# A change to a kernel

A Trainium2 kernel in raw Bass. Each change is traced through the code before it is run; then its result is given, and at the end why.

## The inputs

From the reference program:

~~~python
kernel_name = 'mk_adj_preln_d4_adj_r2_f394b6'
~~~

The reference program's inputs, by name, type and shape:

~~~text
x: float32 [32, 256, 128]
adj: int32 [32, 256, 256]
L0_gnn_W_msg: float32 [128, 128]
L0_gnn_W_upd: float32 [128, 128]
L0_gnn_bias: float32 [128]
L1_gnn_W: float32 [128, 128]
L1_gnn_b: float32 [128]
L1_gnn_a: float32 [64, 1]
L2_gnn_W1: float32 [64, 128]
L2_gnn_b1: float32 [64]
L2_gnn_g1: float32 [64]
L2_gnn_be1: float32 [64]
L2_gnn_W2: float32 [1, 64]
L2_gnn_b2: float32 [1]
L2_gnn_Wg: float32 [128, 128]
L2_gnn_bg: float32 [128]
L2_gnn_gg: float32 [128]
L2_gnn_beg: float32 [128]
L2_gnn_Wt: float32 [128, 256]
L2_gnn_bt: float32 [128]
~~~

## The kernel

This version passes the check below. Parts that the changes do not touch are left out, as marked.

~~~python
from contextlib import ExitStack
import concourse.bass as bass
from concourse import mybir
F32 = mybir.dt.float32
BF16 = mybir.dt.bfloat16
I32 = mybir.dt.int32
ALU = mybir.AluOpType
ACT = mybir.ActivationFunctionType
AX_X = mybir.AxisListType.X
P = 128
B = 32
N = 256
F = 128
T = N // P
HEADS = 4
HD = F // HEADS
MID = 64
HALF = N // 2
GROUPS = 4
ROWS = P // GROUPS
STEPS = ROWS // 2
CHUNK = GROUPS * T * HALF
WRAP = N + HALF
RING = 4
PAIR_BANKS = 4
NEG = -9.0e15
EPS = 1e-5
SCORE_SCALE = float(F) ** -0.5
KEPT = STEPS // 2
MADE = STEPS - KEPT
KEPT_SLOTS = 2
SQ_LAG = 3
KEEP_LAG = 3
LINEAR_LAG = 4
PAIRS = float(B * N * N)
BOUNCE_AT = 2
S_OUT_AT, EXP_AT, YG_OUT_AT = 1, 10, 6
FULL_AT, TR_AT, YT_AT, YG_AT = 6, 12, 14, 4
MASK_AT, NORM_AT, TRC_AT, YTC_AT, BY_AT = 11, 14, 1, 5, 10
def wait(eng, sem, count):
    if not isinstance(count, int) or count > 0:
        eng.wait_ge(sem, count)
def sweep(eng, depth, body):
    first = depth + 2 + depth % 2
    for n in range(first):
        body(n, n % 2)
    with eng.Fori(first // 2, B // 2) as pair:
        body(pair * 2, 0)
        body(pair * 2 + 1, 1)
    for n in range(B, B + depth):
        body(n, n % 2)
def is_kept(k):
    return k % 2 == 0
def has(b):
    return not isinstance(b, int) or 0 <= b < B
def build(nc, x, adj, w_msg, w_upd, bias0, w_l1, b_l1, a_l1, w1, b1, g1, be1, w2, b2, wg, bg, gg, beg, wt, bt, out):
    skew = nc.dram_tensor("skew", (T, P, N), F32, kind="Internal")
    kept = nc.dram_tensor("kept", (B * KEPT, P, CHUNK), F32, kind="Internal")
    with ExitStack() as ctx:
        def sb(name, shape, dt=F32):
            return ctx.enter_context(nc.sbuf_tensor(name, shape, dt))
        def sem(name):
            return ctx.enter_context(nc.semaphore(name))
        XR = sb("XR", [P, B * N])
        MN = sb("MN", [P, B * T * N], BF16)
        HT3 = sb("HT3", [P, B * WRAP])
        YG = sb("YG", [P, B * N])
        H = sb("H", [P, 2, T, F])
        HT = sb("HT", [P, 2, N])
        D = sb("D", [P, RING, 2, CHUNK])
        L = sb("L", [P, 2, CHUNK])
        K = sb("K", [P, KEPT_SLOTS, CHUNK])
        AJ = D[:, 0, 0, :].bitcast(I32).rearrange("p (s n) -> p s n", s=2)
        A01 = D[:, 0, 1, :].rearrange("p (s n) -> p s n", s=2)
        ZM = D[:, 1, 0, 0:2 * T * (F + 1)].rearrange("p (s t f) -> p s t f", s=2, t=T)
        ZU = D[:, 1, 1, 0:2 * T * F].rearrange("p (s n) -> p s n", s=2)
        PR = D[:, 0:2, :, :]
        PTA = D[:, 2:4, :, :]
        V = L[:, 0, 0:2 * T * HEADS * (HD + 1)].rearrange("p (s t h d) -> p s t h d", s=2, t=T, h=HEADS)
        TMP = L[:, 1, 0:N]
        EI = L[:, 1, N:N + 2 * T * HEADS].rearrange("p (s t h) -> p s t h", s=2, t=T)
        WJ = YG[:, 0:HEADS * P].rearrange("p (h i) -> p h i", h=HEADS)
        WV = YG[:, 1024:1024 + F + HEADS]
        BV = YG[0:1, 1280:1280 + F + HEADS]
        WM = YG[:, 2048:2048 + 2 * F].rearrange("p (h d) -> p h d", d=HD)
        W01 = YG[:, 2304:2304 + 2 * F]
        B0 = YG[:, 2560:2560 + F]
        WL1 = WV[:, 0:F]
        BL1 = YG[:, 2816:2816 + F]
        AB = YG[:, 2944:2944 + 2 * HD]
        WGN = YG[:, 3008:3008 + F]
        WTN = YG[:, 3136:3136 + 2 * F]
        SD = YG[:, 5120:5120 + B * STEPS]
        SQ = YG[:, 6144:6144 + B * STEPS]
        SM = sb("SM", [P, 1, T * N])
        PT = sb("PT", [P, 1, T * N])
        SM3 = D[:, 0, 0, :].rearrange("p (s n) -> p s n", s=2)
        OUT = D[:, 1, 0, 0:2 * N].rearrange("p (s n) -> p s n", s=2)
        PT3 = D[:, 0, 1, :].rearrange("p (s n) -> p s n", s=2)
        SS = HT[:, 0, :]
        YT = HT[:, 1, :]
        STATS = sb("STATS", [P, B * T * 8])
        ST = STATS[:, 0:B * T * 6]
        MS = STATS[:, B * T * 6:B * T * 7]
        VB = STATS[:, B * T * 7:B * T * 8]
        U = STATS[:, :].rearrange("p (t j) -> p t j", t=T)
        VA = HT[:, 0, 0:B * T]
        RSTD = sb("RSTD", [P, B * T])
        NBIAS = sb("NBIAS", [P, B * T])
        BY = sb("BY", [P, B * 6])
        MV = sb("MV", [P, 4])
        small = sb("small", [P, 64])
        mx = sb("mx", [P, 2, 8])
        rs = sb("rs", [P, 2, 8])
        ident = sb("ident", [P, P])
        eye0 = H[:, 1, 0, :]
        fold = YG[:, 7168:7168 + P]
        ones = sb("ones", [P, P])
        WA = sb("WA", [P, 2 * HEADS])
        CE = sb("CE", [P, 2 * HEADS])
        W1N = YG[0:MID, 7424:7424 + F]
        W1T = sb("W1T", [P, 2 * MID])
        PC = sb("PC", [P, 16])
        W2P = sb("W2P", [P, 2 * ROWS])
        VP = sb("VP", [P, 2 * ROWS])
        WGT = sb("WGT", [P, F])
        WTT = sb("WTT", [P, 2, F])
        BTR = sb("BTR", [1, F])
        PSUM = ctx.enter_context(nc.psum_tensor("PSUM", [P, 4096], F32))
        PW = [PSUM[:, i * 1024:(i + 1) * 1024] for i in range(PAIR_BANKS)]
        PS = [PSUM[:, i * 512:(i + 1) * 512] for i in (6, 7)]
        B1, G1, BE1, W2C, B2C = (PC[:, i:i + 1] for i in range(5))
        BG, GG, BEG = (PC[:, i:i + 1] for i in range(5, 8))
        SCALE1, SHIFT1, C0, SC0 = (PC[:, i:i + 1] for i in range(8, 12))
        SCALEY, SHIFTY = PC[:, 12:13], PC[:, 13:14]
        SLIN = PC[:, 14:15]
        def xr(b, t=None):
            return XR[:, bass.ds(b * N, N)] if t is None else XR[:, bass.ds(b * N + t * F, F)]
        def mn(b, t=None):
            return MN[:, bass.ds(b * T * N, T * N)] if t is None else MN[:, bass.ds(b * T * N + t * N, N)]
        X_LOADS = 4
        x_loaded = [sem(f"x_loaded{i}") for i in range(X_LOADS)]
        par_loaded = sem("par_loaded")
        adj_loaded = [sem(f"adj_loaded{i}") for i in range(2)]
        const_made = sem("const_made")
        prep_pe = sem("prep_pe")
        prep_v = sem("prep_v")
        vchain = sem("vchain")
        vstep = sem("vstep")
        astep = sem("astep")
        pstep = sem("pstep")
        ln_ready = sem("ln_ready")
        sd_ready = sem("sd_ready")
        sd_root = sem("sd_root")
        names = ["h", "t", "ht"]
        R = {}
        for lay in ("0", "1", "2", "3"):
            for nme in names:
                R[nme + lay] = sem(f"{nme}_ready{lay}")
        z0 = sem("z0_ready"); zm0 = sem("zm0_ready"); zu0 = sem("zu0_ready"); a01_ready = sem("a01_ready")
        agg0 = sem("agg0_ready"); deg0 = sem("deg0"); rdeg0 = sem("rdeg0"); o0 = sem("o0"); xr0 = sem("xr0"); st0 = sem("st0")
        ve1 = sem("ve1_ready"); v1 = sem("v1_ready"); ej1 = sem("ej1_ready"); ei1 = sem("ei1_ready"); zmask1 = sem("zmask1"); zl1 = sem("zl1"); mx1 = sem("mx1")
        p1 = sem("p1_ready"); pt1 = sem("pt1_ready"); ptc1 = sem("ptc1_ready"); o1 = sem("o1_ready")
        r1 = sem("r1"); n1 = sem("n1"); xr1 = sem("xr1"); st1 = sem("st1")
        ht3 = sem("ht3")
        diff_a = sem("diff_a"); abs_a = sem("abs_a"); pair_a = sem("pair_a")
        sq_a = sem("sq_a"); out_a = sem("out_a"); stored_a = [sem(f"stored_a{i}") for i in range(2)]; back_b = [sem(f"back_b{i}") for i in range(KEPT_SLOTS)]
        consts_b = sem("consts_b")
        diff_b = sem("diff_b"); abs_b = sem("abs_b"); pair_b = sem("pair_b"); relu_b = [sem("kept_relu_b"), sem("made_relu_b")]; lin_b = sem("lin_b"); direct_b = sem("direct_b"); score_b = sem("score_b")
        s_out = sem("s_out"); skewed = sem("skewed"); zeroed = sem("zeroed"); u_in = sem("u_in")
        full_b = sem("full_b"); mask_b = sem("mask_b"); max_b = sem("max_b"); exp_b = sem("exp_b"); rec_b = sem("rec_b")
        norm_b = sem("norm_b"); tr_b = sem("tr_b"); trc_b = sem("trc_b"); h_b = sem("h_b"); yt_b = sem("yt_b"); ytc_b = sem("ytc_b")
        yg_b = sem("yg_b"); ygs_b = sem("ygs_b"); by_b = sem("by_b")
        bn_y = sem("bn_y"); yl1 = sem("yl1"); yl2 = sem("yl2"); hx = sem("hx"); o2 = sem("o2"); xr2 = sem("xr2"); st2 = sem("st2")
        g3 = sem("g3"); m3 = sem("m3"); mx3 = sem("mx3"); ms3 = sem("ms3"); e3 = sem("e3"); tr3 = sem("tr3"); pt3 = sem("pt3"); hc3 = sem("hc3"); av3 = sem("av3")
        rc3 = sem("rc3"); fin3 = sem("fin3"); stored = [sem(f"stored{i}") for i in range(2)]
        block = ctx.enter_context(nc.Block())
        params = [
            (W01[:, 0:F], w_msg), (W01[:, F:2 * F], w_upd), (WL1[:, :], w_l1),
            (B0[:, :], bias0.rearrange("(a f) -> a f", a=1).broadcast_to([P, F])),
            (BL1[:, :], b_l1.rearrange("(a f) -> a f", a=1).broadcast_to([P, F])),
            (AB[:, :], a_l1.rearrange("d a -> a d").broadcast_to([P, 2 * HD])),
            (W1N[:, :], w1), (WGN[:, :], wg), (WTN[:, :], wt),
            (BTR[:, :], bt.rearrange("(a f) -> a f", a=1)),
            (B2C, b2.rearrange("(a f) -> a f", a=1).broadcast_to([P, 1])),
            (BG, bg.rearrange("(p a) -> p a", a=1)), (GG, gg.rearrange("(p a) -> p a", a=1)),
            (BEG, beg.rearrange("(p a) -> p a", a=1)),
        ]
        for half in range(2):
            rows = slice(half * MID, (half + 1) * MID)
            params += [(PC[rows, 0:1], b1.rearrange("(p a) -> p a", a=1)),
                       (PC[rows, 1:2], g1.rearrange("(p a) -> p a", a=1)),
                       (PC[rows, 2:3], be1.rearrange("(p a) -> p a", a=1)),
                       (PC[rows, 3:4], w2.rearrange("a p -> p a"))]
        @block.sync
        def _(sp):
            per = B // X_LOADS
            for i in range(X_LOADS):
                src = x[i * per:(i + 1) * per].rearrange("b (t p) f -> p (b t) f", p=P)
                dst = XR[:, i * per * N:(i + 1) * per * N].rearrange("p (g f) -> p g f", f=F)
                sp.dma_start(dst, src).then_inc(x_loaded[i], 16)
                if i == 0:
                    for dst, src in params:
                        with nc.allow_non_contiguous_dma(reason="a few parameters"):
                            sp.dma_start(dst, src).then_inc(par_loaded, 16)
            def known(value):
                return value if isinstance(value, int) else sp.snap(value)
            def load_adj(b, s):
                start, used = known(b * (N * N)), known(b - 1)
                wait(sp, a01_ready, used)
                sp.dma_start(AJ[:, s, :].rearrange("p (t j) -> p t j", t=T),
                             bass.AP(adj.tensor, start, [[N, P], [P * N, T], [1, N]])).then_inc(adj_loaded[s], 16)
            for b in range(2):
                load_adj(b, b)
            with sp.Fori(1, B // 2) as pair:
                load_adj(pair * 2, 0)
                load_adj(pair * 2 + 1, 1)
            def keep(b):
                for m in range(KEPT):
                    start, ready = known(b * (KEPT * P * CHUNK)), known(b * KEPT + m + 1)
                    sp.wait_ge(out_a, ready)
                    sp.dma_start(bass.AP(kept, start + m * P * CHUNK, [[CHUNK, P], [1, CHUNK]]),
                                 L[:, m % 2, :]).then_inc(stored_a[m % 2], 16)
            with sp.Fori(0, B) as b:
                keep(b)
            for i in range(2):
                sp.wait_ge(stored_a[i], 16 * B * KEPT // 2)
            sp.wait_ge(zeroed, 1)
            sp.dma_start(skew[:, :, :].rearrange("t p j -> p t j"), U[:, :, :]).then_inc(skewed, 16)
            sp.wait_ge(skewed, 16)
            def back(b, m):
                start, used = known(b * (KEPT * P * CHUNK)), known(b * STEPS + 2 * (m - KEPT_SLOTS) + 1)
                wait(sp, score_b, used)
                sp.dma_start(K[:, m % KEPT_SLOTS, :],
                             bass.AP(kept, start + m * P * CHUNK, [[CHUNK, P], [1, CHUNK]])).then_inc(back_b[m % KEPT_SLOTS], 16)
            def bounce(b):
                sp.wait_ge(s_out, b + 1)
                sp.dma_start(bass.AP(skew, 1, [[N + 1, P], [1, HALF]]), SS[:, 0:HALF]).then_inc(skewed, 16)
                sp.dma_start(bass.AP(skew, P * N + 1, [[N + 1, P], [1, HALF - 1]]), SS[:, HALF + 1:N]).then_inc(skewed, 16)
                sp.wait_ge(skewed, b * 32 + 48)
                sp.dma_start(U[:, :, :], skew[:, :, :].rearrange("t p j -> p t j")).then_inc(u_in, 16)
            def second_pass(b):
                for m in range(KEPT):
                    back(b, m)
                    if m == BOUNCE_AT and has(b - 1):
                        bounce(b - 1)
# ... lines 247 to 250 left out
            def store(b, s):
                start, ready = known(b * (N * F)), known(b + 1)
                sp.wait_ge(fin3, ready)
                sp.dma_start(bass.AP(out.tensor, start, [[F, P], [P * F, T], [1, F]]),
                             OUT[:, s, :].rearrange("p (t f) -> p t f", t=T)).then_inc(stored[s], 16)
# ... lines 256 to 261 left out
        def _(pool):
            pool.memset(ident[:, :], 0.0).then_inc(const_made, 1)
            pool.memset(fold[:, :], 0.0).then_inc(const_made, 1)
            pool.wait_ge(const_made, 2)
            pool.affine_select(out=ident[:, :], in_=ident[:, :], compare_op=ALU.not_equal, fill=1.0,
                               base=0, pattern=[[-1, P]], channel_multiplier=1).then_inc(const_made, 1)
            for n, off in enumerate((0, MID, -MID)):
                pool.affine_select(out=fold[:, :], in_=fold[:, :], compare_op=ALU.not_equal, fill=1.0,
                                   base=off, pattern=[[-1, P]], channel_multiplier=1).then_inc(const_made, 1)
                pool.wait_ge(const_made, 4 + n)
            pool.memset(ones[:, :], 1.0).then_inc(const_made, 1)
        @block.scalar
        def _(act):
            def root(n):
                act.wait_ge(sd_ready, n)
                act.activation(VA, VA, ACT.Sqrt).then_inc(sd_root, 1)
            def normalised(b, s, free, ready):
                wait(act, *free)
                for t in range(T):
                    ins = act.activation(H[:, s, t, :], xr(b, t), ACT.Relu,
                                         bias=NBIAS[:, bass.ds(b * T + t, 1)], scale=RSTD[:, bass.ds(b * T + t, 1)])
                ins.then_inc(ready, 1)
# ... lines 284 to 313 left out
                def transposed_out(t):
                    if has(b):
                        act.wait_ge(pt1, b * T + t + 1)
                        wait(act, o1, b - 1)
                        act.activation(PTA[:, s, t, :], PW[2][:, :], ACT.Copy).then_inc(ptc1, 1)
# ... lines 319 to 342 left out
            def layer2(n, u):
                if has(n):
                    normalised(n, u, (R["t2"], n - 1), R["h2"])
            sweep(act, 0, layer2)
            def first_pass(b):
                for k in range(STEPS):
                    n = b * STEPS + k
                    act.wait_ge(diff_a, n + 1)
                    act.activation(D[:, k % RING, :, :], D[:, k % RING, :, :], ACT.Abs,
                                   accum_out=SD[:, bass.ds(n, 1)]).then_inc(abs_a, 1)
                    if k >= SQ_LAG:
                        squares(b, k - SQ_LAG)
                    elif has(b - 1):
                        squares(b - 1, k - SQ_LAG + STEPS)
            def squares(b, k):
                n = b * STEPS + k
                if is_kept(k):
                    act.wait_ge(out_a, b * KEPT + k // 2 + 1)
                else:
                    act.wait_ge(pair_a, n + 1)
                act.activation(PW[k % PAIR_BANKS], PW[k % PAIR_BANKS], ACT.Square,
                               accum_out=SQ[:, bass.ds(n, 1)]).then_inc(sq_a, 1)
# ... lines 365 to 372 left out
            def relus(b, k):
                if is_kept(k):
                    m = k // 2
                    wait(act, lin_b, b * KEPT + m)
                    act.wait_ge(back_b[m % KEPT_SLOTS], (b * (KEPT // KEPT_SLOTS) + m // KEPT_SLOTS + 1) * 16)
                    source = K[:, m % KEPT_SLOTS, :]
                else:
                    wait(act, score_b, b * STEPS + k - 1)
                    act.wait_ge(pair_b, b * MADE + k // 2 + 1)
                    source = PW[k // 2 % 2]
                act.activation(L[:, k % 2, :], source, ACT.Relu, bias=SHIFT1, scale=SCALE1).then_inc(relu_b[k % 2], 1)
# ... lines 384 to 397 left out
            def act_tail(b, k):
                if k == YG_OUT_AT and has(b - 1):
                    act.wait_ge(yg_b, b)
                    act.activation(YG[:, bass.ds((b - 1) * N, N)], PS[1][:, N:2 * N], ACT.Identity, bias=BG).then_inc(ygs_b, 1)
                if not has(b):
                    return
                if k == S_OUT_AT:
                    act.wait_ge(score_b, (b + 1) * STEPS)
                    wait(act, skewed, b * 32 + 16 if not isinstance(b, int) or b > 0 else 0)
                    act.activation(SS[:, :], PW[2][:, 0:N], ACT.Identity, bias=C0).then_inc(s_out, 1)
                if k == 6:
# ... lines 409 to 412 left out
                    ins.then_inc(h_b, 1)
                if k == EXP_AT:
                    act.wait_ge(max_b, b + 1)
                    for t in range(T):
# ... lines 417 to 429 left out
            def project(n, u):
                if has(n):
                    wait(act, yl2, n - 1)
                    act.activation(SM3[:, u, 0:N], YG[:, bass.ds(n * N, N)], ACT.Identity, bias=SHIFTY,
                                   scale=SCALEY).then_inc(yl1, 1)
                if has(n - 1):
                    wait(act, o2, n - 2)
                    act.activation(HT[:, 1 - u, :], HT3[:, bass.ds((n - 1) * WRAP, N)], ACT.Copy).then_inc(hx, 1)
# ... lines 438 to 463 left out
        def _(pe):
# ... lines 465 to 471 left out
            def transposes(b, s, bank, h_ready, t_ready):
                pe.wait_ge(h_ready, b + 1)
                for t in range(T):
                    ins = pe.transpose(bank[:, t * P:(t + 1) * P], H[:, s, t, :], ident[:, :])
                ins.then_inc(t_ready, 1)
# ... lines 477 to 529 left out
                def transposed_probabilities(t):
                    b = n - 4
                    if has(b):
                        pe.wait_ge(p1, b * T + t + 1)
                        wait(pe, ptc1, b * T + t)
                        for jt in range(T):
                            for h in range(HEADS):
                                ins = pe.transpose(PW[2][:, (jt * HEADS + h) * P:(jt * HEADS + h + 1) * P],
                                                   PR[:, u, t, h * N + jt * P:h * N + (jt + 1) * P], ident[:, :])
                        ins.then_inc(pt1, 1)
# ... lines 540 to 548 left out
            def layer2(n, u):
                if has(n):
                    wait(pe, ht3, n - 1)
                    transposes(n, u, PS[u], R["h2"], R["t2"])
            sweep(pe, 0, layer2)
            def pair_matmuls(d, channels):
                for c in range(2):
                    for half in range(2):
                        ins = pe.matmul(channels[half * MID:(half + 1) * MID, c * 512:(c + 1) * 512], W1T[:, 0:MID],
                                        d[:, half, c * 512:(c + 1) * 512], start=True, stop=True)
                return ins
            def first_pass(b):
                for k in range(STEPS):
                    n = b * STEPS + k
                    pe.wait_ge(abs_a, n + 1)
                    wait(pe, sq_a, n - PAIR_BANKS + 1)
                    pair_matmuls(D[:, k % RING, :, :], PW[k % PAIR_BANKS]).then_inc(pair_a, 1)
# ... lines 566 to 575 left out
            def score_matmuls(b, k):
                if is_kept(k):
                    pe.wait_ge(lin_b, b * KEPT + k // 2 + 1)
                else:
                    pe.wait_ge(relu_b[1], b * MADE + k // 2 + 1)
                at = ROWS - 1 - 2 * k
                rectified = K[:, k // 2 % KEPT_SLOTS, :] if is_kept(k) else L[:, 1, :]
                for g in range(GROUPS):
                    ins = pe.matmul(PW[2][g * ROWS:(g + 1) * ROWS, 0:N], W2P[:, at:at + ROWS],
                                    rectified[:, g * N:(g + 1) * N], start=False, stop=k == STEPS - 1)
                ins.then_inc(score_b, 1)
            def linear_matmuls(k):
                at = ROWS - 1 - 2 * k
                for half in range(2):
                    for g in range(GROUPS):
                        ins = pe.matmul(PW[2][g * ROWS:(g + 1) * ROWS, 0:N], VP[:, at - half:at - half + ROWS],
                                        D[:, k // 2 % RING, half, g * N:(g + 1) * N], start=k == 1 and half == 0,
                                        stop=False)
                ins.then_inc(direct_b, 1)
# ... lines 595 to 612 left out
            def pe_tail(b, k):
                if k == YG_AT and has(b - 1):
                    pe.wait_ge(ytc_b, b)
                    pe.matmul(PS[1][:, N:2 * N], WGT[:, :], YT[:, :], start=True, stop=True).then_inc(yg_b, 1)
                if not has(b):
                    return
                if k == FULL_AT:
                    pe.wait_ge(u_in, (b + 1) * 16)
                    wait(pe, mask_b, b)
# ... lines 622 to 629 left out
                    ins.then_inc(full_b, 1)
                if k == TR_AT:
                    pe.wait_ge(norm_b, b + 1)
                    wait(pe, ygs_b, b)
# ... lines 634 to 637 left out
                    ins.then_inc(tr_b, 1)
                if k == YT_AT:
                    pe.wait_ge(trc_b, b + 1)
                    pe.wait_ge(h_b, b + 1)
# ... lines 642 to 700 left out
        def _(dve):
            done = [0]
            def chain(ins):
                done[0] += 1
                ins.then_inc(own, 1)
                dve.wait_ge(own, done[0])
            own = vchain
            def ln_stats(b):
                for t in range(T):
                    ins = dve.bn_stats(ST[:, bass.ds((b * T + t) * 6, 6)], xr(b, t))
                return ins
            def ln_finish(n_root, n_ln):
                s = ST[:, :].rearrange("p (g k) -> p g k", k=6)
                chain(dve.tensor_tensor(MS[:, :], s[:, :, 1], s[:, :, 4], ALU.add))
                chain(dve.tensor_tensor(VB[:, :], s[:, :, 1], s[:, :, 4], ALU.subtract))
                chain(dve.tensor_tensor(VA, s[:, :, 2], s[:, :, 5], ALU.add))
                chain(dve.tensor_tensor(VB[:, :], VB[:, :], VB[:, :], ALU.mult))
                chain(dve.tensor_scalar(VA, VA, 1.0 / F, EPS, ALU.mult, ALU.add))
                dve.scalar_tensor_tensor(VA, VB[:, :], 0.25, VA, ALU.mult, ALU.add).then_inc(sd_ready, 1)
                dve.wait_ge(sd_root, n_root)
                chain(dve.reciprocal(RSTD[:, :], VA))
                dve.scalar_tensor_tensor(NBIAS[:, :], MS[:, :], -0.5, RSTD[:, :], ALU.mult, ALU.mult).then_inc(ln_ready, 1)
# ... lines 723 to 819 left out
            def layer2(n, u):
                if has(n):
                    dve.wait_ge(R["t2"], n + 1)
                    dve.tensor_copy(HT3[:, bass.ds(n * WRAP, N)], PS[u][:, 0:N])
                    dve.tensor_copy(HT3[:, bass.ds(n * WRAP + N, HALF)], PS[u][:, 0:HALF]).then_inc(ht3, 1)
            sweep(dve, 0, layer2)
            dve.wait_ge(ht3, B)
            def differences(b, k, slot, halves=(0, 1)):
                for half in halves:
                    at = b * WRAP + 2 * k + half
                    ahead = bass.AP(HT3, at + 1, [[B * WRAP, P], [ROWS, GROUPS], [P - 1, T], [1, HALF]])
                    here = bass.AP(HT3, at, [[B * WRAP, P], [ROWS, GROUPS], [P, T], [0, HALF]])
                    ins = dve.tensor_tensor(D[:, slot, half, :].rearrange("p (g t d) -> p g t d", g=GROUPS, t=T),
                                            ahead, here, ALU.subtract)
                return ins
            def take_out(b, k):
                if not is_kept(k):
                    return
                m = k // 2
                dve.wait_ge(pair_a, b * STEPS + k + 1)
                wait(dve, stored_a[m % 2], (b * (KEPT // 2) + m // 2) * 16)
                dve.tensor_copy(L[:, m % 2, :], PW[k % PAIR_BANKS]).then_inc(out_a, 1)
            def first_pass(b):
                for k in range(STEPS):
                    wait(dve, pair_a, b * STEPS + k - RING + 1)
                    differences(b, k, k % RING).then_inc(diff_a, 1)
                    if k >= KEEP_LAG:
                        take_out(b, k - KEEP_LAG)
                    elif has(b - 1):
                        take_out(b - 1, k - KEEP_LAG + STEPS)
# ... lines 850 to 888 left out
            def second_pass(b):
                for k in range(STEPS):
                    if not is_kept(k):
                        m = k // 2
                        wait(dve, direct_b, b * MADE + m - RING + 1)
                        differences(b, k, m % RING, [0])
                        if k > LINEAR_LAG:
                            linear(b, k - 1 - LINEAR_LAG)
                        elif has(b - 1):
                            linear(b - 1, k - 1 - LINEAR_LAG + STEPS)
                        differences(b, k, m % RING, [1]).then_inc(diff_b, 1)
                    dve_tail(b - 1, k)
            def linear(b, k):
                dve.wait_ge(relu_b[0], b * KEPT + k // 2 + 1)
                both = K[:, k // 2 % KEPT_SLOTS, :]
                dve.scalar_tensor_tensor(both, both, SLIN, L[:, 0, :], ALU.mult, ALU.add).then_inc(lin_b, 1)
            def dve_tail(b, k):
                if k == TRC_AT and has(b - 1):
                    dve.wait_ge(tr_b, b)
                    wait(dve, yt_b, b - 1)
                    dve.tensor_copy(PT[:, 0, :], PS[1][:, :]).then_inc(trc_b, 1)
                if k == YTC_AT and has(b - 1):
                    dve.wait_ge(yt_b, b)
                    wait(dve, yg_b, b - 1)
                    dve.tensor_copy(YT[:, :], PS[1][:, 0:N]).then_inc(ytc_b, 1)
                if k == BY_AT and has(b - 1):
                    dve.wait_ge(ygs_b, b)
                    dve.bn_stats(BY[:, bass.ds((b - 1) * 6, 6)], YG[:, bass.ds((b - 1) * N, N)]).then_inc(by_b, 1)
                if not has(b):
                    return
                if k == MASK_AT:
                    dve.wait_ge(full_b, b + 1)
                    wait(dve, tr_b, b)
                    dve.tensor_tensor(SM[:, 0, :], PS[0][:, :], mn(b), ALU.add).then_inc(mask_b, 1)
                    dve.wait_ge(mask_b, b + 1)
                    dve.tensor_reduce(mx[:, 0, 0:T], SM[:, 0, :].rearrange("p (t j) -> p t j", t=T), AX_X, ALU.max,
                                      negate=True).then_inc(max_b, 1)
                if k == NORM_AT:
                    dve.wait_ge(exp_b, b + 1)
                    dve.reciprocal(rs[:, 0, 2:2 + T], rs[:, 0, 0:T]).then_inc(rec_b, 1)
# ... lines 929 to 999 left out
_INS = ['x', 'adj', 'L0_gnn_W_msg', 'L0_gnn_W_upd', 'L0_gnn_bias', 'L1_gnn_W', 'L1_gnn_b', 'L1_gnn_a',
        'L2_gnn_W1', 'L2_gnn_b1', 'L2_gnn_g1', 'L2_gnn_be1', 'L2_gnn_W2', 'L2_gnn_b2', 'L2_gnn_Wg', 'L2_gnn_bg',
        'L2_gnn_gg', 'L2_gnn_beg', 'L2_gnn_Wt', 'L2_gnn_bt']
def kernel(**inputs):
# ... lines 1004 to 1009 left out
    for name in _INS:
        a = _np.ascontiguousarray(inputs[name])
        arrays[f"in_{name}_dram"] = a
        args.append(nc.dram_tensor(f"in_{name}_dram", a.shape, _mybir.dt.from_np(a.dtype), kind="ExternalInput").ap())
    args.append(nc.dram_tensor("out_dram", (B, N, F), _mybir.dt.float32, kind="ExternalOutput").ap())
# ... lines 1015 to 1018 left out
~~~

## The check

Each version is built for the chip and then run in the instruction-level simulator with its race detector on. The run must end, and the outputs must be finite and agree with the reference within bounds. A version can fail by a data race, a semaphore race, a deadlock, NaN or inf, wrong values, a read of memory that it has not written, or a refusal by the build. The simulator fills memory that was never written with NaN and refuses most reads of bytes that still belong to an earlier tile. The race detector takes semaphore waits and drains, with what follows from them, as order. Queue order serves between TensorE's matmuls and transposes, except in the row-tile case below; on another engine it does not order a compute instruction's write after an earlier compute instruction's read, whatever the distance. It also counts as data races, when nothing orders them, two engines on one PSUM bank and 32-partition quadrant, reads included; two matmuls from different row tiles of one tiling mode into one bank and quadrant; and two Pool instructions in which different Q7 cores both read or both write the same 16 partitions, the cores being counted from each operand's start partition. A wait on an engine's compute instruction covers its earlier compute instructions. Most reads of SBUF or PSUM bytes last written under another tensor's name are refused, padding included.

## Change 1, to the kernel above

~~~diff
--- before.py
+++ after.py
@@ -34,9 +34,9 @@
 LINEAR_LAG = 4
 PAIRS = float(B * N * N)
 BOUNCE_AT = 2
-S_OUT_AT, EXP_AT, YG_OUT_AT = 1, 10, 6
-FULL_AT, TR_AT, YT_AT, YG_AT = 6, 12, 14, 4
-MASK_AT, NORM_AT, TRC_AT, YTC_AT, BY_AT = 11, 14, 1, 5, 10
+S_OUT_AT, EXP_AT, YG_OUT_AT = 1, 10, 4
+FULL_AT, TR_AT, YT_AT, YG_AT = 6, 12, 14, 2
+MASK_AT, NORM_AT, TRC_AT, YTC_AT, BY_AT = 11, 14, 1, 3, 8
 def wait(eng, sem, count):
     if not isinstance(count, int) or count > 0:
         eng.wait_ge(sem, count)
~~~

### Trace

1. The diff has one hunk with three changed lines. YG_OUT_AT goes 6 to 4 (ACT: reads PS[1][:, N:2N], writes YG, yg_b to ygs_b). YG_AT goes 4 to 2 (PE: reads YT, writes PS[1][:, N:2N], ytc_b to yg_b). YTC_AT goes 5 to 3 (DVE: reads PS[1][:, 0:N], writes YT, yt_b to ytc_b). BY_AT goes 10 to 8 (DVE: reads YG, writes BY, ygs_b to by_b). No shape, operand, buffer or count changes, so legality and space stay as they were.

2. Counts. Each moved branch is guarded by `has(b - 1)`. In tail(1, ·), DVE waits yt_b>=1, PE waits ytc_b>=1, ACT waits yg_b>=1 and BY waits ygs_b>=1. In tail(16, ·) every target is 16; in tail(32, ·) it is 32. Each branch still fires once per tail call whose k covers it, so the 32 increments remain. The k values 2, 3, 4 and 8 lie inside 0..15. Increments and targets are independent of k.

3. Does bank 7 (PS[1]) keep its order? TR writes it after `wait(pe, ygs_b, b)`. TRC reads it after `tr_b`. YT writes after `trc_b`. YTC reads after `yt_b`. YG writes columns 256..511 after `ytc_b`. ACT reads after `yg_b` and raises ygs_b, which the next TR awaits. That ring rests on semaphores alone, so TensorE never writes while ACT or DVE reads. The Trainium skill on PSUM asks for guarding by bank and quadrant, and each handover here does that.

4. YT is HT[:, 1, :]. Its rewrite has `wait(dve, yg_b, b - 1)`, so PE's previous read is complete. SS is HT[:, 0, :], so S_OUT and the skew DMAs touch other bytes. PT is rewritten at TRC_AT after `yt_b`; unmoved.

5. Did an unmoved access lean on a moved wait by program order? ACT's `if k == 6` block ends in h_b and its body is left out. Earlier, YG_OUT at k=6 came just before it, and `act.wait_ge(yg_b, b)` implies yt_b>=b through ytc_b. If the block rewrites the operand of the previous YT matmul, that wait is useful. At k=4 it precedes the block still more. On DVE, MASK at 11 and NORM at 14 still follow both moved branches. On PE, FULL at 6 and TR at 12 still follow YG. TRC at 1 still comes before YTC at 3. No pair in the printed tails swaps order on one engine; only YG_OUT and the k=6 block cease to share a step.

6. Can the earlier waits close a cycle? Number steps from the start of one second pass, with dve_tail(b-1, k) as printed; the PE and ACT loops are left out. If they use the same offset, YT is at PE step 14, TRC at DVE 17, YTC at DVE 19 (was 21), YG at PE 18 (was 20), YG_OUT at ACT 20 (was 22), BY at DVE 24 (was 26).

7. DVE 19 waits for PE 14. PE 14 needs TRC at DVE 17, already issued. If PE also needs score 14 by then, that needs lin_b for k=14: `linear(b - 1, k - 1 - LINEAR_LAG + STEPS)` at k=3 gives 14, and it is issued before `dve_tail(b - 1, k)`. So even lag zero closes.

8. PE 18 waits for DVE 19, which needs relu 14. Relu 14 waits lin_b for k=12 (DVE 17) and back_b for m=7, whose load needs score_b of 11. Relu 13 needs score_b of 12, so scores 0..11, plus pair 13. Those are PE work well before step 18 for any modest lag. S_OUT at ACT 17 needs score 15, hence relu 15; so relu 14 must precede ACT 17 already, or the earlier version would hang too.

9. DVE 19 also waits direct_b: m=1 gives next base 8+1-4+1=6, so six linear matmuls, through k=11. That is early enough. The wait at PE 18 moves two steps before its former place, and its producer moves by the same two.

10. ACT 20 waits for PE 18, which now needs less DVE work than before. BY at DVE 24 waits for ACT 20. Relus up to k=4 there use K loads m<=2, and `back(b, m)` for m=2 is issued before the bounce at BOUNCE_AT=2. So nothing up to there waits on the bounce; PE FULL at 22 is later than YG.

11. YG also holds SD, SQ and early weights. Slice 0 is written in tail(1, 4) instead of tail(1, 6), still two whole passes after second-pass work starts; SD begins at slice 20. The final reads of SD and SQ are left out, but a two-step shift inside a later pass does not approach them. BY is ordered on YG by ygs_b.

12. Weighing: no data race is visible, since each handover has its semaphore. The riskiest access is DVE's earlier read of PS[1] at k=3 with its possible cycle; `dve.wait_ge(yt_b, b)` orders it and linear(14) issued beforehand frees PE. The hidden PE and ACT lags leave a small deadlock risk. The forecast is a pass.

Verdict before the run: it passes the check (chance of passing: 88 in 100).

### Result

The version passed the check.

## Why change 1 passed

A near version deadlocked:

~~~text
DeadlockException: Deadlock detected!
simulate(): machine quiescent with 5 timeline(s) still parked — deadlock:
  Core 0: DVE waits for PE, PE waits for DVE.
  The program has branches, so an instruction said to be still to come may never run.
  Core 0: DVE is stuck at I-5805 (RegisterAlu, just before kernel.py:913): yt_b (Sem186) is 0 and must be >= 1. PE I-3228 (Matmult, kernel.py:643) would add 1, but comes 2 instructions after I-3226, where PE is stuck; 2 more instructions would add to it.
[cut]
~~~

From that version to this one:

~~~diff
--- before.py
+++ after.py
@@ -35,7 +35,7 @@
 PAIRS = float(B * N * N)
 BOUNCE_AT = 2
-S_OUT_AT, EXP_AT, YG_OUT_AT = 1, 9, 4
-FULL_AT, TR_AT, YT_AT, YG_AT = 6, 10, 12, 2
-MASK_AT, NORM_AT, TRC_AT, YTC_AT, BY_AT = 11, 13, 15, 1, 8
+S_OUT_AT, EXP_AT, YG_OUT_AT = 1, 10, 4
+FULL_AT, TR_AT, YT_AT, YG_AT = 6, 12, 14, 2
+MASK_AT, NORM_AT, TRC_AT, YTC_AT, BY_AT = 11, 14, 1, 3, 8
 def wait(eng, sem, count):
     if not isinstance(count, int) or count > 0:
~~~

The change moves the copy `YTC_AT` from step 5 to 3, towards `TRC_AT`, which stays at 1. Both branches of `dve_tail(b, k)` serve batch b-1, and they must run in that order. TRC does `dve.wait_ge(tr_b, b)` and raises `trc_b`. The PE block at `YT_AT` waits on `pe.wait_ge(trc_b, b + 1)` before it raises `yt_b`. Only then can YTC pass `dve.wait_ge(yt_b, b)`. With 1 < 3, DVE has issued the TRC copy of the same tail before it stops for `yt_b`.

The near version has `TRC_AT` at 15 and `YTC_AT` at 1. In tail(1, 1) DVE waits for `yt_b` >= 1, while its first TRC copy stands 14 steps later in its own stream. The message gives exactly that value: `yt_b` is 0 and must be >= 1, and the increment from PE I-3228 comes 2 instructions after I-3226, where PE is stuck. I-3226 is likely the wait on `trc_b`; the visible message does not name its semaphore. The near version's other different constants do not matter to this cycle.

The rule comes from the code: an engine must issue a producer before it waits for something that depends on it. The moved buffer handovers keep their own semaphores: `ytc_b`, `yg_b` and `ygs_b`.

On a chip. No chip run of this version is shown, and a pass in the simulator leaves that open.

The trace in hindsight. Step 3 sets out the ring tr_b, trc_b, yt_b, ytc_b, yg_b, ygs_b, and step 5 notes that TRC at 1 still comes before YTC at 3. Step 7 then shows that the copy is issued before the wait; these decide the case. The recounts hold: 3 - 1 - 4 + 16 = 14 for the linear call, 8 + 1 - 4 + 1 = 6 for `direct_b`, and the `back` of m = 7 waits for 2 * 5 + 1 = 11 scores above the pass's base.

Steps 6, 8 and 10 rested on assumed PE and ACT tail offsets, and steps 5 and 11 touched left-out lines. The pass settles, for the simulator, the deadlock doubt about the hidden lags and the possible race there.

To carry over. When step constants of a software pipeline move, check on each engine that the producer copy for a batch (here TRC) is issued before that engine waits on a result which another engine makes from it (here `yt_b` for YTC), with batch offsets counted.
